# A change to a kernel

A Trainium2 kernel in raw Bass. Each change is traced through the code before it is run; then its result is given, and at the end why.

## The inputs

The reference program's inputs, by name, type and shape:

~~~text
dense_ctx: float32 [1024, 16]
ids: int32 [1024, 24]
tbl_0: float32 [1000, 16]
tbl_1: float32 [125000, 16]
tbl_2: float32 [125000, 16]
tbl_3: float32 [1250, 16]
tbl_4: float32 [1000, 16]
tbl_5: float32 [12500, 16]
tbl_6: float32 [1250, 16]
tbl_7: float32 [12500, 16]
tbl_8: float32 [1000, 16]
tbl_9: float32 [1250, 16]
tbl_10: float32 [1000, 16]
tbl_11: float32 [1250, 16]
tbl_12: float32 [12500, 16]
tbl_13: float32 [1250, 16]
tbl_14: float32 [1000, 16]
tbl_15: float32 [1250, 16]
tbl_16: float32 [1250, 16]
tbl_17: float32 [12500, 16]
tbl_18: float32 [1000, 16]
tbl_19: float32 [125000, 16]
tbl_20: float32 [125000, 16]
tbl_21: float32 [125000, 16]
tbl_22: float32 [1250, 16]
tbl_23: float32 [125000, 16]
W_top1: float32 [208, 512]
b_top1: float32 [512]
W_top2: float32 [512, 256]
b_top2: float32 [256]
W_top3: float32 [256, 1]
L0_rec_W0: float32 [576, 64]
L0_rec_W1: float32 [1536, 64]
L0_rec_W2: float32 [1536, 64]
~~~

## The kernel

This version passes the check below.

~~~python
from contextlib import ExitStack
import numpy as np
import concourse.bass as bass
from concourse import mybir
F32 = mybir.dt.float32
BF16 = mybir.dt.bfloat16
I32 = mybir.dt.int32
ALU = mybir.AluOpType
ACT = mybir.ActivationFunctionType
AX_X = mybir.AxisListType.X
P = 128
B, F, D = 1024, 24, 16
H = 64
TILES = B // P
COLS = D * P
BLK = 512
HALF = 2 * BLK
PARTS = 3
FP = PARTS * F
N1 = 512
N2 = 256
JS = F // 2 + 1
J_CHUNK = P // F
L1_CHUNKS = -(-JS // J_CHUNK)
L1_ROWS = [F * min(J_CHUNK, JS - J_CHUNK * c) for c in range(L1_CHUNKS)]
COMMON_ROWS = J_CHUNK * F
L2_CHUNKS = F // 2
SEL_L2 = 0
SEL_L1 = SEL_L2 + L2_CHUNKS * P
SEL_COMMON = SEL_L1 + L1_CHUNKS * COMMON_ROWS
SEL_FIELDS = SEL_COMMON + COMMON_ROWS
SEL_COLS = SEL_FIELDS + F
L2_ITEMS = [("L2", c, h) for c in range(L2_CHUNKS) for h in range(2)]
L1_ITEMS = [[("L1", c, h) for c in range(L1_CHUNKS)] for h in range(2)]
L2_BEFORE, L2_BETWEEN = 14, 4
FULL = (L2_ITEMS[:L2_BEFORE] + L1_ITEMS[0] + L2_ITEMS[L2_BEFORE:L2_BEFORE + L2_BETWEEN] + L1_ITEMS[1]
        + L2_ITEMS[L2_BEFORE + L2_BETWEEN:])
PER_STEP = len(FULL)
FIRST_ITEMS = L1_ITEMS[0] + L1_ITEMS[1]
PRO = len(FIRST_ITEMS)
LAG = 3
PAIR_BUFS = 6
COMMON_AT = (11, 12)
DMA_CHUNKS = [1, 3, 5, 7, 9, 11]
DMA_BUFS = 3
def by_dma(what):
    return what[0] == "L2" and what[1] in DMA_CHUNKS
def spread_list(items, commons):
    uses = []
    for n, what in enumerate(items):
        uses += [("common", h) for h in range(2) if commons and n == COMMON_AT[h]]
        if not by_dma(what):
            uses.append(("item", n))
    return uses
SPREADS = spread_list(FULL, True)
SPREADS_LAST = spread_list(L2_ITEMS, False)
SPLIT_AT = 5
SIDE = {5: ("x2t", 0), 6: ("x2t", 1), 7: ("xt", 0), 8: ("xt", 1), 10: ("gram", 0), 12: ("gram", 1),
        13: ("gram", 2), 15: ("gram", 3), 17: ("x0t", 0)}
SIDE_FIRST = {n: s for n, s in SIDE.items() if s[0] in ("xt", "x0t")}
SIDE_LAST = {n: s for n, s in SIDE.items() if s[0] != "xt"}
GK = 4
GROUPS = P // 8
NC = L2_CHUNKS + 1
def build_tower(nc, ids, tables, w0a, w0b, w1, w2, wt1a, wt1b, bt1, wt2, bt2, wt3, dense_t, sel_in,
                mask_in, ident_in, out):
    with ExitStack() as ctx:
        def sb(name, shape, dt=F32):
            return ctx.enter_context(nc.sbuf_tensor(name, shape, dt))
        def sem(name):
            return ctx.enter_context(nc.semaphore(name))
        sel = sb("sel", [FP, SEL_COLS], BF16)
        mask = sb("mask", [P, 8])
        ident = sb("ident", [P, P])
        ident_b = sb("ident_b", [P, P], BF16)
        w0_a = sb("w0_a", [COMMON_ROWS, L1_CHUNKS, H])
        w0_b = sb("w0_b", [COMMON_ROWS, L1_CHUNKS, H])
        w0 = sb("w0", [COMMON_ROWS, L1_CHUNKS, H])
        w1_sb = sb("w1_sb", [P, L2_CHUNKS, H])
        w2_sb = sb("w2_sb", [P, L2_CHUNKS, H])
        wt1a_sb = sb("wt1a_sb", [P, N1])
        wt1b_sb = sb("wt1b_sb", [H + D, N1])
        wt2_sb = sb("wt2_sb", [P, N1 // P, N2])
        wt3_sb = sb("wt3_sb", [P, N2 // P])
        bt1_sb = sb("bt1_sb", [P, N1 // P])
        bt2_sb = sb("bt2_sb", [P, N2 // P])
        ids_sb = sb("ids_sb", [P, TILES, F], I32)
        emb = [sb(f"emb{s}", [P, F * D]) for s in range(2)]
        rest = sb("rest", [P, F * D])
        parts = sb("parts", [P, D, FP], BF16)
        x0parts = [sb(f"x0parts{s}", [FP, COLS], BF16) for s in range(2)]
        common = sb("common", [COMMON_ROWS, COLS])
        x1 = [sb(f"x1_{s}", [P, COLS]) for s in range(2)]
        spread_in = [sb(f"spread_in{s}", [P, COLS]) for s in range(DMA_BUFS)]
        pairs = [sb(f"pairs{s}", [P, HALF]) for s in range(PAIR_BUFS)]
        x2 = sb("x2", [H, COLS])
        x2t = sb("x2t", [P, GROUPS, H])
        x0diag = sb("x0diag", [P, GROUPS, 2, 8, NC])
        gram = sb("gram", [P, NC, B])
        z1 = sb("z1", [P, 2 * TILES, BLK // D])
        zin_b = sb("zin_b", [H + D, B])
        h2 = sb("h2", [P, N2 // P, B])
        y = sb("y", [1, B])
        def h1(m):
            return x1[m // 2][:, (m % 2) * B:(m % 2 + 1) * B]
        x0_dram = [nc.dram_tensor(f"x0_dram{s}", (F, COLS), F32).ap() for s in range(2)]
        spread = [ctx.enter_context(nc.psum_tensor(f"spread{s}", [P, HALF], F32)) for s in range(2)]
        acc2 = ctx.enter_context(nc.psum_tensor("acc2", [P, 2, BLK], F32))
        acc1 = ctx.enter_context(nc.psum_tensor("acc1", [P, BLK], F32))
        misc = ctx.enter_context(nc.psum_tensor("misc", [P, BLK], F32))
        misc_b = misc[0:FP, :].bitcast(BF16)
        const_in = sem("const_in")
        mlp_in = sem("mlp_in")
        ids_in = sem("ids_in")
        const_done = sem("const_done")
        gathered = [sem(f"gathered{s}") for s in range(2)]
        split_step = sem("split_step")
        misc_ready = sem("misc_ready")
        misc_free = sem("misc_free")
        spread_ready = sem("spread_ready")
        common_done = sem("common_done")
        x0_stored = [sem(f"x0_stored{s}") for s in range(2)]
        spread_landed = [sem(f"spread_landed{s}") for s in range(DMA_BUFS)]
        pairs_done = sem("pairs_done")
        main_done = sem("main_done")
        x1_done = sem("x1_done")
        z1_done = sem("z1_done")
        x2_done = sem("x2_done")
        z_ready = sem("z_ready")
        z_fold = sem("z_fold")
        z_copied = sem("z_copied")
        mlp_ready = sem("mlp_ready")
        mlp_done = sem("mlp_done")
        stored = sem("stored")
        def item(i, n):
            return PRO + PER_STEP * i + n
        def uses_of(i):
            return SPREADS if has_next(i) else SPREADS_LAST
        def spread_number(i, use):
            return (2 + PRO) + len(SPREADS) * i + uses_of(i).index(use)
        def spread_slot(i, use):
            return uses_of(i).index(use) % 2
        def rounds(i):
            return 2 if isinstance(i, int) and i == 0 else 2 + len(SIDE_FIRST) + len(SIDE) * (i - 1)
        def side_of(i):
            if isinstance(i, int) and i == 0:
                return SIDE_FIRST
            if isinstance(i, int) and i == TILES - 1:
                return SIDE_LAST
            return SIDE
        def items_of(i):
            return L2_ITEMS if isinstance(i, int) and i == TILES - 1 else FULL
        def has_next(i):
            return not (isinstance(i, int) and i == TILES - 1)
        def has_last(i):
            return not (isinstance(i, int) and i == 0)
        def after(eng, s, value):
            if not (isinstance(value, int) and value <= 0):
                eng.wait_ge(s, value)
        def cols(h, half):
            return slice((2 * h + half) * BLK, (2 * h + half + 1) * BLK)
        def group_cols(t, k):
            return t[:, k * P:(k + 1) * P]
        def steps(eng, body):
            body(0, 0)
            with eng.Fori(0, (TILES - 2) // 2) as turn:
                body(turn * 2 + 1, 1)
                body(turn * 2 + 2, 0)
            body(TILES - 1, 1)
        block = ctx.enter_context(nc.Block())
        @block.sync
        def _(sp):
            sp.dma_start(ids_sb[:, :, :], ids.rearrange("(t p) f -> p t f", p=P)).then_inc(ids_in, 16)
            for dst, src in ((sel, sel_in), (ident, ident_in), (mask, mask_in), (w0_a, w0a), (w0_b, w0b),
                             (w1_sb, w1), (w2_sb, w2)):
                sp.dma_start(dst[:], src).then_inc(const_in, 16)
            for dst, src in ((wt1a_sb[:, :], wt1a), (wt1b_sb[:, :], wt1b), (wt2_sb[:, :, :], wt2), (wt3_sb[:, :], wt3),
                             (bt1_sb[:, :], bt1), (bt2_sb[:, :], bt2), (zin_b[H:H + D, :], dense_t)):
                sp.dma_start(dst, src).then_inc(mlp_in, 16)
            def load_spread(j, i, slot):
                c, buf = DMA_CHUNKS[j], j % DMA_BUFS
                items = items_of(i)
                if j >= DMA_BUFS:
                    sp.wait_ge(pairs_done, item(i, items.index(("L2", DMA_CHUNKS[j - DMA_BUFS], 1))) + 1)
                elif has_last(i):
                    sp.wait_ge(pairs_done, item(i, FULL.index(("L2", DMA_CHUNKS[j - DMA_BUFS], 1)) - PER_STEP) + 1)
                if j == 0:
                    sp.wait_ge(x0_stored[slot], (i - slot) * 8 + 16)
                for e in range(2):
                    sp.dma_start(spread_in[buf][e * H:(e + 1) * H, :],
                                 x0_dram[slot][2 * c + e:2 * c + e + 1, :].to_broadcast([H, COLS]))\
                        .then_inc(spread_landed[buf], 16)
            def body(i, slot):
                for j in range(len(DMA_CHUNKS)):
                    load_spread(j, i, slot)
            steps(sp, body)
            sp.wait_ge(mlp_done, 8 + 4 + 2)
            sp.dma_start(out.rearrange("b o -> o b"), y[:, :]).then_inc(stored, 16)
            sp.wait_ge(stored, 16)
        @block.gpsimd
        def _(pool):
            pool.wait_ge(ids_in, 16)
            for t in range(TILES):
                if t >= 2:
                    pool.wait_ge(split_step, 4 * (t - 1))
                e3 = emb[t % 2][:, :].rearrange("p (f d) -> p f d", f=F)
                for f in range(F):
                    pool.indirect_dma_start(
                        out=e3[:, f, :], out_offset=None, in_=tables[f],
                        in_offset=bass.IndirectOffsetOnAxis(ap=ids_sb[:, t, f:f + 1], axis=0),
                    ).then_inc(gathered[t % 2], 16)
        @block.vector
        def _(dve):
            dve.wait_ge(const_in, 16 * 7)
            dve.tensor_copy(ident_b[:, :], ident[:, :]).then_inc(const_done, 1)
            dve.tensor_tensor(w0[:, :, :], w0_a[:, :, :], w0_b[:, :, :], ALU.add).then_inc(const_done, 1)
            for k in range(GROUPS):
                last = dve.tensor_copy(x0diag[:, k, :, :, L2_CHUNKS],
                                       mask[:, :].rearrange("p (a b) -> p a b", a=1).to_broadcast([P, 2, 8]))
            last.then_inc(const_done, 1)
            def split(t, slot, before):
                src = emb[slot][:, :].rearrange("p (f d) -> p d f", f=F)
                r = rest[:, :].rearrange("p (d f) -> p d f", f=F)
                dve.wait_ge(gathered[slot], (t - slot) * (8 * F) + 16 * F)
                after(dve, misc_ready, before)
                dve.tensor_copy(parts[:, :, 0:F], src).then_inc(split_step, 1)
                dve.wait_ge(split_step, 4 * t + 1)
                dve.tensor_tensor(r, src, parts[:, :, 0:F], ALU.subtract).then_inc(split_step, 1)
                dve.wait_ge(split_step, 4 * t + 2)
                dve.tensor_copy(parts[:, :, F:2 * F], r).then_inc(split_step, 1)
                dve.wait_ge(split_step, 4 * t + 3)
                dve.tensor_tensor(parts[:, :, 2 * F:3 * F], r, parts[:, :, F:2 * F], ALU.subtract)\
                    .then_inc(split_step, 1)
            def product(number, what, source, slot, buf):
                layer, c, h = what
                rows = P if layer == "L2" else L1_ROWS[c]
                other = x1[slot] if layer == "L2" else common
                after(dve, main_done, number - PAIR_BUFS + 1)
                dve.tensor_tensor(pairs[buf][0:rows, :], source[0:rows, :],
                                  other[0:rows, h * HALF:(h + 1) * HALF], ALU.mult).then_inc(pairs_done, 1)
            def sum_x1(tile, h):
                dve.tensor_reduce(z1[:, bass.ds(tile * 2 + h, 1), :].rearrange("p a (k r) -> p (a k) r", r=8),
                                  acc1[:, :].rearrange("p (k d r) -> p k r d", d=D, r=8),
                                  AX_X, ALU.add).then_inc(z1_done, 1)
            split(0, 0, 0)
            for n, what in enumerate(FIRST_ITEMS):
                dve.wait_ge(common_done, what[2] + 1)
                if n == 5:
                    dve.wait_ge(x1_done, 1)
                dve.wait_ge(spread_ready, 2 + n + 1)
                product(n, what, spread[n % 2], 0, n % PAIR_BUFS)
                if n == 5:
                    sum_x1(0, 0)
            z_at0 = [n for n, w in enumerate(FULL) if w[0] == "L1" and w[2] == 0][-1] + LAG + 3
            def body(i, slot):
                for n, what in enumerate(items_of(i)):
                    layer, c, h = what
                    if n == SPLIT_AT and has_next(i):
                        split(i + 1, 1 - slot, last_transposes(i))
                    if c == 0 and layer == "L2":
                        dve.wait_ge(x1_done, 2 * i + h + 1)
                    if c == 0 and layer == "L1":
                        dve.wait_ge(common_done, 2 * (i + 1) + h + 1)
                    if n == z_at0 and has_next(i):
                        dve.wait_ge(x1_done, 2 * (i + 1) + 1)
                    if by_dma(what):
                        j = DMA_CHUNKS.index(c)
                        source = spread_in[j % DMA_BUFS][:, h * HALF:(h + 1) * HALF]
                        landed = len(DMA_CHUNKS) // DMA_BUFS * i + j // DMA_BUFS + 1
                        dve.wait_ge(spread_landed[j % DMA_BUFS], 32 * landed)
                    else:
                        source = spread[spread_slot(i, ("item", n))]
                        dve.wait_ge(spread_ready, spread_number(i, ("item", n)) + 1)
                    product(item(i, n), what, source, slot, n % PAIR_BUFS)
                    if n == 1:
                        sum_x1(i, 1)
                    if n == z_at0 and has_next(i):
                        sum_x1(i + 1, 0)
            def last_transposes(i):
                if isinstance(i, int) and i == 0:
                    return 2
                order = [s for _, s in sorted(SIDE.items())]
                done = order.index(("xt", 1)) + 1
                if isinstance(i, int) and i == 1:
                    return 2 + 2
                return rounds(i) - len(SIDE) + done
            steps(dve, body)
        @block.scalar
        def _(act):
            def copy(dst, src):
                return act.activation(dst, src, ACT.Copy)
            def take(number, what, slot, i):
                kind, r = what
                act.wait_ge(misc_ready, number + 1)
                if kind == "xt":
                    copy(x0parts[1 - slot][:, :].rearrange("p (k d r) -> p d k r", d=D, r=8)[:, r * 8:(r + 1) * 8],
                         misc_b.rearrange("p (d k r) -> p d k r", d=8, r=8)).then_inc(misc_free, 1)
                elif kind == "x0t":
                    x0 = misc[:, 0:GROUPS * F].rearrange("p (k e c) -> p k e c", k=GROUPS, e=2)
                    for b in range(8):
                        last = act.activation(x0diag[:, :, :, b, 0:L2_CHUNKS], x0, ACT.Copy, scale=mask[:, b:b + 1])
                    last.then_inc(misc_free, 1)
                elif kind == "x2t":
                    copy(x2t[:, r * 8:(r + 1) * 8, :], misc[:, :].rearrange("p (k h) -> p k h", k=8))\
                        .then_inc(misc_free, 1)
                else:
                    at = (i - 1) * P + r * GK * 8
                    copy(gram[:, :, bass.ds(at, GK * 8)],
                         misc[:, 0:GK * 8 * NC].rearrange("p (b c) -> p c b", c=NC)).then_inc(misc_free, 1)
            def take_common(number, buf, h, tile, slot):
                if h == 0:
                    after(act, x0_stored[1 - slot], (tile - 1 + slot) * 8)
                act.wait_ge(spread_ready, number + 1)
                copy(common[:, h * HALF:(h + 1) * HALF], spread[buf][0:COMMON_ROWS, :]).then_inc(common_done, 1)
                if h == 1:
                    act.wait_ge(common_done, 2 * tile + 2)
                    act.dma_start(x0_dram[slot], common[0:F, :]).then_inc(x0_stored[slot], 16)
            def take_x1(last_item, h, slot):
                act.wait_ge(main_done, last_item + 1)
                for half in range(2):
                    for dup in range(2):
                        last = copy(x1[slot][dup * H:(dup + 1) * H, cols(h, half)], acc1[half * H:(half + 1) * H, :])
                last.then_inc(x1_done, 1)
            def take_x2(last_item, h):
                act.wait_ge(main_done, last_item + 1)
                for half in range(2):
                    last = copy(x2[:, cols(h, half)], acc2[half * H:(half + 1) * H, h, :])
                last.then_inc(x2_done, 1)
            act.wait_ge(const_in, 16 * 7)
            take(0, ("xt", 0), 1, 0)
            take(1, ("xt", 1), 1, 0)
            for h in range(2):
                take_common(h, h, h, 0, 0)
            for h in range(2):
                take_x1(3 * h + 2, h, 0)
            def last_l1(h):
                return [n for n, w in enumerate(FULL) if w[0] == "L1" and w[2] == h][-1]
            def body(i, slot):
                side = side_of(i)
                if has_last(i):
                    take_x2(item(i, -2), 0)
                    take_x2(item(i, -1), 1)
                at = {}
                rnd = 0
                for n in range(len(items_of(i)) + LAG):
                    if n in side:
                        take(rounds(i) + rnd, side[n], slot, i)
                        rnd += 1
                    if has_next(i):
                        for h in range(2):
                            if n == COMMON_AT[h]:
                                use = ("common", h)
                                take_common(spread_number(i, use), spread_slot(i, use), h, i + 1, 1 - slot)
                        for h in range(2):
                            if n == last_l1(h) + LAG:
                                take_x1(item(i, last_l1(h)), h, 1 - slot)
            steps(act, body)
            act.wait_ge(main_done, item(TILES - 1, len(L2_ITEMS)))
            for h in range(2):
                for half in range(2):
                    last = copy(x2[:, cols(h, half)], acc2[half * H:(half + 1) * H, h, :])
                last.then_inc(x2_done, 1)
            base = rounds(TILES - 1) + len(SIDE_LAST)
            for r, what in enumerate([("x2t", 0), ("x2t", 1)] + [("gram", r) for r in range(4)]):
                take(base + r, what, 0, TILES)
            act.wait_ge(z1_done, 2 * TILES)
            for half in range(2):
                copy(zin_b[0:H, :].rearrange("p (t e b) -> p e t b", e=2, b=BLK // D)[:, half],
                     z1[half * H:(half + 1) * H, :, :]).then_inc(z_copied, 1)
            act.wait_ge(z_fold, 1)
            for b in range(2):
                copy(gram[H:P, L2_CHUNKS, b * BLK:(b + 1) * BLK], acc1[b * H:(b + 1) * H, :]).then_inc(z_copied, 1)
            for n in range(8):
                m, b = n // 2, n % 2
                act.wait_ge(mlp_ready, n + 1)
                if n == 0:
                    act.wait_ge(mlp_in, 16 * 7)
                act.activation(h1(m)[:, b * BLK:(b + 1) * BLK], spread[n % 2][:, 0:BLK], ACT.Relu,
                               bias=bt1_sb[:, m:m + 1]).then_inc(mlp_done, 1)
            for n in range(4):
                m, b = n // 2, n % 2
                act.wait_ge(mlp_ready, 8 + n + 1)
                act.activation(h2[:, m, b * BLK:(b + 1) * BLK], spread[n % 2][:, 0:BLK], ACT.Relu,
                               bias=bt2_sb[:, m:m + 1]).then_inc(mlp_done, 1)
            for b in range(2):
                act.wait_ge(mlp_ready, 12 + b + 1)
                copy(y[:, b * BLK:(b + 1) * BLK], spread[b][0:1, 0:BLK]).then_inc(mlp_done, 1)
        @block.tensor
        def _(pe):
            def spread_x0(first, rows, src, h, ring):
                for half in range(2):
                    last = pe.matmul(spread[ring][0:rows, half * BLK:(half + 1) * BLK], sel[:, first:first + rows],
                                     src[:, cols(h, half)], start=True, stop=True)
                last.then_inc(spread_ready, 1)
            def spread_item(what, x0, x0_next, ring):
                layer, c, h = what
                if layer == "L2":
                    spread_x0(SEL_L2 + c * P, P, x0, h, ring)
                else:
                    spread_x0(SEL_L1 + c * COMMON_ROWS, L1_ROWS[c], x0_next, h, ring)
            def contract(number, what, tile, buf):
                layer, c, h = what
                if c == 0 and layer == "L2":
                    after(pe, x2_done, 2 * (tile - 1) + h + 1)
                if c == 0 and layer == "L1":
                    after(pe, z1_done, 2 * tile + h)
                pe.wait_ge(pairs_done, number + 1)
                chunks = L2_CHUNKS if layer == "L2" else L1_CHUNKS
                for half in range(2):
                    rows = P if layer == "L2" else L1_ROWS[c]
                    w = w1_sb[:, c, :] if layer == "L2" else w0[0:rows, c, :]
                    acc = acc2[half * H:(half + 1) * H, h, :] if layer == "L2" else acc1[half * H:(half + 1) * H, :]
                    last = pe.matmul(acc, w, pairs[buf][0:rows, half * BLK:(half + 1) * BLK],
                                     start=(c == 0), stop=(c == chunks - 1))
                last.then_inc(main_done, 1)
            def side_waits(number, what, i):
                after(pe, misc_free, number)
                if what[0] == "x2t":
                    pe.wait_ge(x2_done, 2 * i)
            def side_round(number, what, slot, i):
                kind, r = what
                if kind == "xt":
                    pe.wait_ge(split_step, 4 * (i + 1) + 4)
                    for d in range(8):
                        last = pe.transpose(misc_b[:, d * P:(d + 1) * P], parts[:, r * 8 + d, :], ident_b[:, :])
                elif kind == "x0t":
                    for k in range(GROUPS):
                        last = pe.matmul(misc[:, k * F:(k + 1) * F], group_cols(x0parts[slot][:, :], k),
                                         sel[:, SEL_FIELDS:SEL_FIELDS + F], start=True, stop=True)
                elif kind == "x2t":
                    for k in range(8):
                        last = pe.transpose(misc[:, k * H:(k + 1) * H], group_cols(x2[:, :], r * 8 + k),
                                            ident[0:H, 0:H])
                else:
                    for k in range(GK):
                        for e in range(2):
                            last = pe.matmul(misc[e * H:(e + 1) * H, k * 8 * NC:(k + 1) * 8 * NC],
                                             x2t[:, r * GK + k, :], x0diag[:, r * GK + k, e, :, :],
                                             start=True, stop=True)
                last.then_inc(misc_ready, 1)
            pe.wait_ge(const_done, 3)
            side_round(0, ("xt", 0), 1, -1)
            side_waits(1, ("xt", 1), -1)
            side_round(1, ("xt", 1), 1, -1)
            pe.wait_ge(misc_free, 2)
            for h in range(2):
                spread_x0(SEL_COMMON, COMMON_ROWS, x0parts[0], h, h)
            for n, what in enumerate(FIRST_ITEMS):
                if n < 2:
                    pe.wait_ge(common_done, n + 1)
                else:
                    pe.wait_ge(pairs_done, n - 1)
                spread_item(what, None, x0parts[0], n % 2)
                if n >= 2:
                    contract(n - 2, FIRST_ITEMS[n - 2], 0, (n - 2) % PAIR_BUFS)
            for n in range(PRO - 2, PRO):
                contract(n, FIRST_ITEMS[n], 0, n % PAIR_BUFS)
            def body(i, slot):
                side = side_of(i)
                items = items_of(i)
                rnd = 0
                uses = uses_of(i)
                for n, what in enumerate(items):
                    late = n in side and side[n][0] == "x2t"
                    if n in side:
                        side_waits(rounds(i) + rnd, side[n], i)
                        if not late:
                            side_round(rounds(i) + rnd, side[n], slot, i)
                    todo = [("common", h) for h in range(2) if has_next(i) and n == COMMON_AT[h]]
                    todo += [] if by_dma(what) else [("item", n)]
                    for use in todo:
                        q = uses.index(use)
                        if q < 2 and not has_last(i):
                            pe.wait_ge(pairs_done, item(i, q - 2) + 1)
                        elif q < 2:
                            pe.wait_ge(pairs_done, item(i, SPREADS[q - 2][1] - PER_STEP) + 1)
                        elif uses[q - 2][0] == "item":
                            pe.wait_ge(pairs_done, item(i, uses[q - 2][1]) + 1)
                        else:
                            pe.wait_ge(common_done, 2 + 2 * i + uses[q - 2][1] + 1)
                        buf = spread_slot(i, use)
                        if use[0] == "common":
                            if use[1] == 0:
                                order = [s for _, s in sorted(side.items())]
                                pe.wait_ge(misc_free, rounds(i) + order.index(("xt", 1)) + 1)
                            spread_x0(SEL_COMMON, COMMON_ROWS, x0parts[1 - slot], use[1], buf)
                        else:
                            spread_item(what, x0parts[slot], x0parts[1 - slot], buf)
                    if n >= LAG:
                        old = items[n - LAG]
                        contract(item(i, n - LAG), old, i if old[0] == "L2" else i + 1, (n - LAG) % PAIR_BUFS)
                    elif has_last(i):
                        contract(item(i, n - LAG), FULL[n - LAG], i - 1, (n - LAG) % PAIR_BUFS)
                    if late:
                        side_round(rounds(i) + rnd, side[n], slot, i)
                    rnd += n in side
            steps(pe, body)
            count = len(L2_ITEMS)
            for n in range(count - LAG, count):
                contract(item(TILES - 1, n), L2_ITEMS[n], TILES - 1, n % PAIR_BUFS)
            pe.wait_ge(x2_done, 2 * TILES)
            base = rounds(TILES - 1) + len(SIDE_LAST)
            side_waits(base, ("x2t", 0), TILES)
            side_round(base, ("x2t", 0), 0, TILES)
            side_waits(base + 1, ("x2t", 1), TILES)
            side_round(base + 1, ("x2t", 1), 0, TILES)
            pe.wait_ge(misc_free, base + 2)
            for r in range(4):
                side_waits(base + 2 + r, ("gram", r), TILES)
                side_round(base + 2 + r, ("gram", r), 0, TILES)
            pe.wait_ge(misc_free, base + 6)
            for c in range(L2_CHUNKS):
                for b in range(2):
                    last = pe.matmul(acc1[b * H:(b + 1) * H, :], w2_sb[:, c, :], gram[:, c, b * BLK:(b + 1) * BLK],
                                     start=(c == 0), stop=(c == L2_CHUNKS - 1))
            last.then_inc(z_fold, 1)
            pe.wait_ge(mlp_in, 16 * 7)
            pe.wait_ge(z_copied, 4)
            for n in range(8):
                m, b = n // 2, n % 2
                if n >= 2:
                    pe.wait_ge(mlp_done, n - 1)
                bank = spread[n % 2][:, 0:BLK]
                pe.matmul(bank, wt1b_sb[:, m * P:(m + 1) * P], zin_b[:, b * BLK:(b + 1) * BLK], start=True, stop=False)
                pe.matmul(bank, wt1a_sb[:, m * P:(m + 1) * P], gram[:, L2_CHUNKS, b * BLK:(b + 1) * BLK],
                          start=False, stop=True).then_inc(mlp_ready, 1)
            pe.wait_ge(mlp_done, 8)
            for n in range(4):
                m, b = n // 2, n % 2
                if n >= 2:
                    pe.wait_ge(mlp_done, 8 + n - 1)
                for k in range(N1 // P):
                    last = pe.matmul(spread[n % 2][:, 0:BLK], wt2_sb[:, k, m * P:(m + 1) * P],
                                     h1(k)[:, b * BLK:(b + 1) * BLK], start=(k == 0), stop=(k == N1 // P - 1))
                last.then_inc(mlp_ready, 1)
            pe.wait_ge(mlp_done, 12)
            for b in range(2):
                for k in range(N2 // P):
                    last = pe.matmul(spread[b][0:1, 0:BLK], wt3_sb[:, k:k + 1], h2[:, k, b * BLK:(b + 1) * BLK],
                                     start=(k == 0), stop=(k == N2 // P - 1))
                last.then_inc(mlp_ready, 1)
def selectors():
    sel = np.zeros((PARTS, F, SEL_COLS), mybir.dt.np(BF16))
    for c in range(L2_CHUNKS):
        for m in range(P):
            sel[:, 2 * c + m // H, SEL_L2 + c * P + m] = 1
    for c in range(L1_CHUNKS):
        for m in range(L1_ROWS[c]):
            sel[:, (m % F + J_CHUNK * c + m // F) % F, SEL_L1 + c * COMMON_ROWS + m] = 1
    for m in range(COMMON_ROWS):
        sel[:, m % F, SEL_COMMON + m] = 1
    for m in range(F):
        sel[:, 2 * (m % L2_CHUNKS) + m // L2_CHUNKS, SEL_FIELDS + m] = 1
    return sel.reshape(FP, SEL_COLS)
def layer1_rows(w):
    w = w.reshape(F, F, H)
    a = np.zeros((L1_CHUNKS, J_CHUNK, F, H), w.dtype)
    b = np.zeros((L1_CHUNKS, J_CHUNK, F, H), w.dtype)
    for j in range(JS):
        for f in range(F):
            g = (f + j) % F
            a[j // J_CHUNK, j % J_CHUNK, f] = w[f, g]
            if 0 < j < F // 2:
                b[j // J_CHUNK, j % J_CHUNK, f] = w[g, f]
    return [np.ascontiguousarray(x.reshape(L1_CHUNKS, COMMON_ROWS, H).transpose(1, 0, 2)) for x in (a, b)]
def kernel(**inputs):
    import concourse.bacc as bacc
    from concourse.bass_utils import run_bass_kernel_spmd
    x = {k: np.asarray(v) for k, v in inputs.items()}
    w0a, w0b = layer1_rows(x["L0_rec_W0"])
    wt1 = x["W_top1"]
    group = np.arange(P)[:, None] % 8 == np.arange(8)[None, :]
    arrays = {
        "ids": x["ids"],
        "w0a": w0a,
        "w0b": w0b,
        "w1": x["L0_rec_W1"].reshape(L2_CHUNKS, P, H).transpose(1, 0, 2),
        "w2": x["L0_rec_W2"].reshape(L2_CHUNKS, P, H).transpose(1, 0, 2),
        "wt1a": wt1[H:3 * H],
        "wt1b": np.concatenate([wt1[0:H], wt1[3 * H:]]),
        "bt1": x["b_top1"].reshape(N1 // P, P).T,
        "wt2": x["W_top2"].reshape(N1 // P, P, N2).transpose(1, 0, 2),
        "bt2": x["b_top2"].reshape(N2 // P, P).T,
        "wt3": x["W_top3"].reshape(N2 // P, P).T,
        "dense_t": x["dense_ctx"].T,
        "sel": selectors(),
        "mask": group.astype(np.float32),
        "ident": np.eye(P, dtype=np.float32),
    }
    for f in range(F):
        arrays[f"tbl_{f}"] = x[f"tbl_{f}"]
    arrays = {k: np.ascontiguousarray(v) for k, v in arrays.items()}
    nc = bacc.Bacc("TRN2", target_bir_lowering=False, num_devices=1)
    ap = {k: nc.dram_tensor(f"in_{k}", v.shape, mybir.dt.from_np(v.dtype), kind="ExternalInput").ap()
          for k, v in arrays.items()}
    out = nc.dram_tensor("out_y", (B, 1), F32, kind="ExternalOutput").ap()
    build_tower(nc, ap["ids"], [ap[f"tbl_{f}"] for f in range(F)], ap["w0a"], ap["w0b"], ap["w1"],
                ap["w2"], ap["wt1a"], ap["wt1b"], ap["bt1"], ap["wt2"], ap["bt2"], ap["wt3"], ap["dense_t"],
                ap["sel"], ap["mask"], ap["ident"], out)
    got = run_bass_kernel_spmd(nc, [{f"in_{k}": v for k, v in arrays.items()}], core_ids=[0])
    return got.results[0]["out_y"]
~~~

## The check

Each version is built for the chip and then run in the instruction-level simulator with its race detector on. The run must end, and the outputs must be finite and agree with the reference within bounds. A version can fail by a data race, a semaphore race, a deadlock, NaN or inf, wrong values, a read of memory that it has not written, or a refusal by the build. The simulator fills memory that was never written with NaN and refuses most reads of bytes that still belong to an earlier tile. The race detector takes semaphore waits and drains, with what follows from them, as order. Queue order serves between TensorE's matmuls and transposes, except in the row-tile case below; on another engine it does not order a compute instruction's write after an earlier compute instruction's read, whatever the distance. It also counts as data races, when nothing orders them, two engines on one PSUM bank and 32-partition quadrant, reads included; two matmuls from different row tiles of one tiling mode into one bank and quadrant; and two Pool instructions in which different Q7 cores both read or both write the same 16 partitions, the cores being counted from each operand's start partition. A wait on an engine's compute instruction covers its earlier compute instructions. Most reads of SBUF or PSUM bytes last written under another tensor's name are refused, padding included.

## Change 1, to the kernel above

~~~diff
--- before.py
+++ after.py
@@ -55,8 +55,8 @@
 SPREADS = spread_list(FULL, True)
 SPREADS_LAST = spread_list(L2_ITEMS, False)
 SPLIT_AT = 5
-SIDE = {5: ("x2t", 0), 6: ("x2t", 1), 7: ("xt", 0), 8: ("xt", 1), 10: ("gram", 0), 12: ("gram", 1),
-        13: ("gram", 2), 15: ("gram", 3), 17: ("x0t", 0)}
+SIDE = {4: ("x2t", 0), 5: ("x2t", 1), 7: ("xt", 0), 9: ("xt", 1), 10: ("gram", 0), 13: ("gram", 1),
+        15: ("gram", 2), 16: ("gram", 3), 18: ("x0t", 0)}
 SIDE_FIRST = {n: s for n, s in SIDE.items() if s[0] in ("xt", "x0t")}
 SIDE_LAST = {n: s for n, s in SIDE.items() if s[0] != "xt"}
 GK = 4
@@ -93,7 +93,7 @@
         x1 = [sb(f"x1_{s}", [P, COLS]) for s in range(2)]
         spread_in = [sb(f"spread_in{s}", [P, COLS]) for s in range(DMA_BUFS)]
         pairs = [sb(f"pairs{s}", [P, HALF]) for s in range(PAIR_BUFS)]
-        x2 = sb("x2", [H, COLS])
+        x2 = sb("x2", [P, 2, BLK])
         x2t = sb("x2t", [P, GROUPS, H])
         x0diag = sb("x0diag", [P, GROUPS, 2, 8, NC])
         gram = sb("gram", [P, NC, B])
@@ -323,9 +323,7 @@
                 last.then_inc(x1_done, 1)
             def take_x2(last_item, h):
                 act.wait_ge(main_done, last_item + 1)
-                for half in range(2):
-                    last = copy(x2[:, cols(h, half)], acc2[half * H:(half + 1) * H, h, :])
-                last.then_inc(x2_done, 1)
+                copy(x2[:, h, :], acc2[:, h, :]).then_inc(x2_done, 1)
             act.wait_ge(const_in, 16 * 7)
             take(0, ("xt", 0), 1, 0)
             take(1, ("xt", 1), 1, 0)
@@ -357,9 +355,7 @@
             steps(act, body)
             act.wait_ge(main_done, item(TILES - 1, len(L2_ITEMS)))
             for h in range(2):
-                for half in range(2):
-                    last = copy(x2[:, cols(h, half)], acc2[half * H:(half + 1) * H, h, :])
-                last.then_inc(x2_done, 1)
+                copy(x2[:, h, :], acc2[:, h, :]).then_inc(x2_done, 1)
             base = rounds(TILES - 1) + len(SIDE_LAST)
             for r, what in enumerate([("x2t", 0), ("x2t", 1)] + [("gram", r) for r in range(4)]):
                 take(base + r, what, 0, TILES)
@@ -429,8 +425,9 @@
                                          sel[:, SEL_FIELDS:SEL_FIELDS + F], start=True, stop=True)
                 elif kind == "x2t":
                     for k in range(8):
-                        last = pe.transpose(misc[:, k * H:(k + 1) * H], group_cols(x2[:, :], r * 8 + k),
-                                            ident[0:H, 0:H])
+                        rows = slice(k // 4 * H, (k // 4 + 1) * H)
+                        last = pe.transpose(misc[:, k * H:(k + 1) * H], group_cols(x2[rows, r, :], k % 4),
+                                            ident[rows, rows])
                 else:
                     for k in range(GK):
                         for e in range(2):
~~~

### Trace

1. Hunks.
- SIDE: side rounds move to items 4, 5, 7, 9, 10, 13, 15, 16, 18, in the same order. Touches `misc`, `misc_ready`, `misc_free`, `x2_done`, `split_step`.
- `x2` goes from [64, 2048] to [128, 2, 512].
- `take_x2` and the tail: one copy `acc2[:, h, :]` to `x2[:, h, :]` instead of two; still one `x2_done` increment per h.
- "x2t" round: the transposes into `misc` take `x2[rows, r, :]` and `ident[rows, rows]`, with rows 0:64 for k = 0..3 and 64:128 for k = 4..7.

2. Does the new layout give the same values? The old group r*8+k covered columns (8r+k)*128, in block 2h+half = (8r+k)//4 = 2r + k//4. So h = r, half = k//4, and the group within the block is k%4. New `x2[half*64+m, h, col]` equals `acc2[half*64+m, h, col]`, so `x2[rows, r, :]` at group k%4 holds the same data. `ident[64:128, 64:128]` is a 64×64 identity, and it starts on partition 64 like the data. The mapping agrees.

3. Are the new copies legal and ordered? ScalarE reads fp32 PSUM, one 2 KiB bank on 128 partitions, and writes SBUF. All 128 partitions of `acc2[:, h, :]` are written by the two halves of `contract`. `act.wait_ge(main_done, last_item + 1)` precedes the read. The next writer waits `after(pe, x2_done, 2 * (tile - 1) + h + 1)`, and the count of two per step is unchanged. `side_waits` for "x2t" waits `x2_done` ≥ 2i, which covers both halves. The rewrite of `x2` at the start of ScalarE's step i+1 follows its `misc_ready` waits of step i, which cover the transposes that read `x2`. `x2` shrinks from 8 KiB to 4 KiB per partition.

4. Item table. PRO = 6 and PER_STEP = 30. Items 0-13 are L2 chunks 0..6, 14-16 are L1 h=0, 17-20 are chunks 7 and 8, 21-23 are L1 h=1, 24-29 are chunks 9..11. Items loaded by DMA are 2, 3, 6, 7, 10, 11, 17, 18, 24, 25, 28, 29. The order of rounds is unchanged, so `rounds`, `last_transposes` and `order.index(("xt", 1))` keep their values. The largest key, 18, lies within the 24 items of the last step.

5. Does step 0 deadlock? SIDE_FIRST is {7, 9, 18}, with round numbers 2, 3, 4.
- TensorE at n=7 waits `split_step` ≥ 8. VectorE splits at n=5, after product 4, which needs the spread of item 4, issued earlier.
- At n=9, round 3 waits `misc_free` ≥ 3, which ScalarE gives at its n=7.
- At n=11, `pe.wait_ge(misc_free, rounds(i) + order.index(("xt", 1)) + 1)` is 4, given at ScalarE n=9.
- At n=18, round 4 waits `misc_free` ≥ 4, already met. ScalarE meets it between `take_x1` at n=19 and `take_common` at n=11 and 12, whose spreads TensorE has issued by then.
Every wait is met by an earlier position.

6. Does step 1 deadlock? rounds(1) = 5.
- ScalarE first waits `main_done` ≥ item(1,-2)+1 = 35 and 36. TensorE issues those contracts at n=1 and n=2.
- At n=3 the contract of item 0 waits `x2_done` ≥ 1. At n=4 `side_waits` needs `x2_done` ≥ 2 and `misc_free` ≥ 5. All come from work already issued.
- Round 5 is issued late at n=4, round 6 at n=5 after `misc_free` ≥ 6, round 7 at n=7.
- VectorE's split waits `misc_ready` ≥ 4, reached in step 0.
- The first gram round, number 9 at n=10, waits `misc_free` ≥ 9, which covers both `x2t` copies (6 and 7).
- ScalarE's order is takes at 4, 5, 7, 9, 10, `take_common` at 11 and 12, takes at 13, 15, 16, 18, `take_x1` at 19 and 26. TensorE at n=13 needs the take of n=10 and `common_done` from n=11. `take_x1` at 19 needs the contract of item 16, issued at TensorE n=19, after round n=18, which needs only the take of n=16.
No cycle closes. Middle steps repeat this with rounds(i) = 5 + 9(i-1); the last step uses base 59 with seven rounds.

7. Do the moves open data hazards? "xt" copies overwrite `x0parts[1 - slot]`, last read by TensorE in the previous step; the `misc_ready` wait on a later TensorE instruction covers those reads. The "x0t" take at 18 overwrites `x0diag` after waiting on `misc_ready` for a round issued after the four gram rounds. Each round's write of `misc` waits `misc_free` ≥ its number, so ScalarE and TensorE do not meet on that bank. These close.

8. Which tiles do the new transposes use? `misc` is [128, 512] fp32, 2 KiB per partition, one bank. Each transpose has a [64, 128] input and writes [128, 64] at columns k*64, so all eight write the same bank on all four quadrants. The Trainium skill, "TensorE: Matmul & The Clock Gate", states that a transpose is a matmul, that the row tile follows the partition where the operands start in SBUF, and that matmuls in distinct row groups run concurrently. In the old code every transpose started at partition 0 with 64 rows: one row tile. Now k = 0..3 start at partition 0 and k = 4..7 at partition 64, each with a contraction of 64 rows. These are two row tiles of the same tiling mode.

9. Does anything order k=3 before k=4? The loop is `for k in range(8): ... last = pe.transpose(...)`, followed by `last.then_inc(misc_ready, 1)`. No wait or drain stands between the two groups, and only the last transpose increments. The check accepts queue order between TensorE instructions except across row tiles of one tiling mode, and it counts two matmuls from different row tiles of one tiling mode into one bank and quadrant as a race when nothing orders them. The Trainium skill, "PSUM — Partial Sum Buffer", says different row tiles cannot access one bank at the same time without software synchronisation, and that disjoint addresses in one bank and quadrant still collide. The columns 0:256 and 256:512 being disjoint therefore does not help. The pair is unordered on every schedule, first at step 1, n=4, round 5.

10. Would the build refuse first? Operands starting at partition 64 are an allowed tile position, both operands share it, and the output starts at partition 0 as before. The fp32 transpose writes fp32. No operand rule is broken by the printed lines.

11. Weighing. Values, semaphore counts, progress and first writes all close in steps 2 to 7. The one fault is the pair of row tiles writing the single bank of `misc` without a wait, which is certain on every schedule and is met at the first "x2t" round of step 1. The run is expected to stop there with a data race on the PSUM bank.

Verdict before the run: it fails with a data race (chance of passing: 7 in 100).

### Result

The version failed with a data race.

~~~text
PsumBankConflict: PSUM bank conflict (core 0): PE WRITE(misc) and the earlier PE WRITE(misc) both use PSUM bank 7, partitions 0-31, and nothing orders them: the earlier instruction is PE instruction #190 and engine PE is only synchronized with PE instructions through #180. PSUM collision: two Tensor Engine matmuls from different row tiles (stationary operands at SBUF partitions 0 and 64, tiling mode 64x128) write the same PSUM bank quadrant (partitions 0-127 and 0-127) without ordering. The PE array runs different row tiles of one tiling mode concurrently; on trn2 this is NRT error 1004 (PSUM_COLLISION) at 4 or more fp32 columns per matmul and silently wrong sums at 1-2 columns.
Prior Instruction I-2182 :  PE Matmult out=[dt.float32@misc_set+192:[[512, 128], [1, 64]]] in=[dt.float32@ident_set:[[128, 64], [1, 64]], dt.float32@x2_set+384:[[1024, 64], [1, 128]]] start_tensor_calc=True stop_tensor_calc=True is_transpose=True tile_size=(64, 128) tile_position=(0, 0) 
Current Instruction I-2183 :  PE Matmult out=[dt.float32@misc_set+256:[[512, 128], [1, 64]]] in=[dt.float32@ident_set+8256:[[128, 64], [1, 64]], dt.float32@x2_set+65536:[[1024, 64], [1, 128]]] start_tensor_calc=True stop_tensor_calc=True is_transpose=True tile_size=(64, 128) tile_position=(64, 0) 
~~~

## Trying a fix

Steps 8 and 9 found this: I-2182 is the k=3 transpose, rows 0:64, column 192; I-2183 is k=4, rows 64:128, column 256, both in bank 7. One 128-row transpose per column group keeps the change's layout and leaves a single row tile.

~~~diff
--- before.py
+++ after.py
@@ -302,5 +302,6 @@
                     last.then_inc(misc_free, 1)
                 elif kind == "x2t":
-                    copy(x2t[:, r * 8:(r + 1) * 8, :], misc[:, :].rearrange("p (k h) -> p k h", k=8))\
+                    copy(x2t[:, r * 8:(r + 1) * 8, :].rearrange("p (e k) h -> p e k h", e=2),
+                         misc[:, :].rearrange("p (k e h) -> p e k h", k=4, e=2))\
                         .then_inc(misc_free, 1)
                 else:
@@ -425,8 +426,6 @@
                                          sel[:, SEL_FIELDS:SEL_FIELDS + F], start=True, stop=True)
                 elif kind == "x2t":
-                    for k in range(8):
-                        rows = slice(k // 4 * H, (k // 4 + 1) * H)
-                        last = pe.transpose(misc[:, k * H:(k + 1) * H], group_cols(x2[rows, r, :], k % 4),
-                                            ident[rows, rows])
+                    for k in range(4):
+                        last = pe.transpose(group_cols(misc[:, :], k), group_cols(x2[:, r, :], k), ident[:, :])
                 else:
                     for k in range(GK):
~~~

Four full-height transposes fill the same 512 columns of misc from one row tile. Column k*128 + e*64 + h holds half e, group k, so the copy must put it in x2t group r*8 + e*4 + k, which its rearranges do. Semaphore counts and buffer sizes stay. The remaining risks are the four-dimensional copy views and a fault hidden behind the first "x2t" round; steps 4 to 7 of the trace leave none visible. Chance of passing: 93 in 100.

The patched version passed the check.

The pass confirms the forecast: the row-tile conflict was the only fault the check found. It was not run on a chip. The patch cures the fault: four transposes from one row tile replace two groups from different ones, with no wait added. It gives up no part of the layout or the single copies. The new SIDE positions, `x2` shape and merged copies were not tested apart, so none is proven alone. The printed code shows no other place to mend.

## Why change 1 failed

The rule that decides is that different row tiles of one tiling mode must not write one PSUM bank and quadrant without software order, even on disjoint columns. It comes from the message and the Trainium skill, "PSUM — Partial Sum Buffer". Before the change all "x2t" transposes started at partition 0, in one row tile, where queue order serves. A chip would be harmed (not run): that page reports error 1004 from 4 fp32 columns per matmul, and these write 64.

The trace in hindsight. The forecast before the first run was right, and steps 8 and 9 decided it. Step 5, if "it" means the wait, is false in "ScalarE meets it between `take_x1` at n=19 and `take_common` at n=11 and 12": `misc_free` reaches 4 at ScalarE's n=9 take of round 3; the take at n=18 raises it to 5. Step 6 is false in "`common_done` from n=11": item 13's spread at TensorE n=13 reuses the buffer of the second common spread, so its wait needs the `take_common` at ScalarE's n=12; the order still closes. On step 10, the build accepted operands at partition 64.

To carry over. When a change moves the start partition of a matmul's or transpose's operands with fewer than 128 rows, list the row tile and the PSUM bank and quadrants of it and of each TensorE instruction that no wait or drain orders with it. Writes from different row tiles of one tiling mode into one bank and quadrant need a wait or drain between them, even on disjoint columns.
